# A change to a kernel

A Trainium2 kernel in raw Bass. Each change is traced through the code before it is run; then its result is given, and at the end why.

## The inputs

From the reference program:

~~~python
kernel_name = 'mk_conv_preact_d2_conv_nchw128_r4_6f4025'
_drawn_inputs = setup_inputs
def setup_inputs(seed: int=0):
    np.random.seed(seed)
    _w = jnp.asarray
    def _rec_inputs():
        import jax
        import jax.numpy as jnp
        _gk = jax.random.key(seed)
        x = -7.109e-05 + 0.9999 * jax.random.normal(jax.random.fold_in(_gk, 1), (8, 32, 64, 64), jnp.float32)
        return x
    x = _rec_inputs()
    def _L0_conv_setup():
        import jax, jax.numpy as jnp
        import numpy as np
        B, CIN, COUT, NH, M1, M2, H, W = (8, 32, 32, 1, 32, 32, 64, 64)
        HC = COUT // NH
        key = jax.random.key(seed)
        k1, k2, k3 = jax.random.split(key, 3)
        x = jax.random.normal(k1, (B, CIN, H, W), jnp.float32)
        scales = jnp.asarray(0.01 * 2.0 ** np.arange(NH), jnp.float32)
        weight = jax.random.normal(k2, (NH, HC, HC, M1, M2), jnp.float32) * scales[:, None, None, None, None]
        fc_w = jax.random.normal(k3, (COUT, CIN), jnp.float32) * np.float32(np.sqrt(2.0 / (CIN + COUT)))
        fc_b = jnp.zeros((COUT,), jnp.float32)
        return {'x': x, 'weight': weight, 'fc_w': fc_w, 'fc_b': fc_b}
    _L0_conv_all = _L0_conv_setup()
    _L0_conv_in = {k: v for k, v in _L0_conv_all.items() if k in ('weight', 'fc_w', 'fc_b')}
    del _L0_conv_all
    def _L1_conv_setup():
        import jax, jax.numpy as jnp
        from jax import lax
        import numpy as np
        B, CIN, COUT, H, W = (16, 32, 32, 32, 32)
        K_NUM, KH, KW = (16, 3, 3)
        key = jax.random.key(seed)
        k1, k2, k3 = jax.random.split(key, 3)
        x = jax.random.normal(k1, (B, CIN, H, W), dtype=jnp.float32)
        dft_weight = jax.random.normal(k2, (K_NUM, COUT, CIN, KH, KW, 2), dtype=jnp.float32) * 0.1
        ksm_w = jax.random.normal(k3, (K_NUM, CIN), dtype=jnp.float32) * 0.05
        bias = jnp.zeros((COUT,), dtype=jnp.float32)
        fbm_scale = jnp.ones((1, COUT, 1, 1), dtype=jnp.float32)
        return {'x': x, 'dft_weight': dft_weight, 'ksm_w': ksm_w, 'bias': bias, 'fbm_scale': fbm_scale}
    _L1_conv_all = _L1_conv_setup()
    _L1_conv_in = {k: v for k, v in _L1_conv_all.items() if k in ('dft_weight', 'ksm_w', 'bias', 'fbm_scale')}
    del _L1_conv_all
    return {'x': x, 'L0_conv_weight': _L0_conv_in['weight'], 'L0_conv_fc_w': _L0_conv_in['fc_w'], 'L0_conv_fc_b': _L0_conv_in['fc_b'], 'L1_conv_dft_weight': _L1_conv_in['dft_weight'], 'L1_conv_ksm_w': _L1_conv_in['ksm_w'], 'L1_conv_bias': _L1_conv_in['bias'], 'L1_conv_fbm_scale': _L1_conv_in['fbm_scale']}
def setup_inputs(seed=0):
    import zlib
    import numpy as np
    out = dict(_drawn_inputs(seed))
    spreads = {'L0_conv_fc_b': (0.0, 0.1), 'L1_conv_bias': (0.0, 0.1), 'L1_conv_fbm_scale': (1.0, 0.2)}
    factors = {}
    for name, (base, spread) in spreads.items():
        noise = np.random.default_rng([zlib.crc32(name.encode()), seed]).standard_normal(out[name].shape)
        drawn = base * np.exp(spread * noise) if base else spread * noise
        out[name] = jnp.asarray(drawn.astype(out[name].dtype))
    for name, factor in factors.items():
        out[name] = (out[name] * factor).astype(out[name].dtype)
    return out
~~~

## The kernel

This version passes the check below. Parts that the changes do not touch are left out, as marked.

~~~python
from contextlib import ExitStack
import numpy as np
import concourse.bass as bass
from concourse import mybir
F32 = mybir.dt.float32
ALU = mybir.AluOpType
ACT = mybir.ActivationFunctionType
AX_X = mybir.AxisListType.X
B, C, H, W = 8, 32, 64, 64
M1 = 32
NPIX = H * W
EPS = 1e-5
K_NUM = 16
CLIP = 10.0
SLOTS = 3
WP = W + 2
UB = 16
SIN60 = float(np.sqrt(3.0) / 2)
CONSTS = ["fwd_h", "fwd_w", "pick", "inv_re", "inv_im", "inv_w", "mean_c", "eye", "spread"]
EPS1 = 128 * CONSTS.index("pick") + 96
LATE = 128 * CONSTS.index("inv_re")
MASK4 = 128 * len(CONSTS)
MASKK = MASK4 + 4
NCONST = MASKK + 4
TAP_N = 9 * 32 + 1
DFT_READ = 12
P_FC, P_KSM, P_FCB, P_BIAS, P_SCALE, P_SCALE_ROW = 0, 32, 48, 49, 50, 51
NPARAM = P_SCALE_ROW + 32
def constants():
    th = 2 * np.pi / H
    m = np.arange(M1)
    h = np.arange(H)
    out = np.zeros((128, NCONST), np.float64)
    def put(name, a):
        k = 128 * CONSTS.index(name)
        out[:, k:k + 128] = a.reshape(128, 128)
    a = np.zeros((2, H, 2, 2, 8, 4))
    for p in range(2):
        for mg in range(4):
            t = th * np.outer(h, 8 * mg + np.arange(8))
            a[p, :, 0, p, :, mg] = np.cos(t)
            a[p, :, 1, p, :, mg] = -np.sin(t)
    put("fwd_h", a)
    t = th * np.outer(h, m)
    a = np.zeros((2, W, 2, 2, M1))
    a[0, :, 0, 0], a[0, :, 0, 1] = np.cos(t), -np.sin(t)
    a[1, :, 0, 0], a[1, :, 0, 1] = np.sin(t), np.cos(t)
    put("fwd_w", a)
    for name, (fr, fi) in (("inv_re", (np.cos, lambda t: -np.sin(t))), ("inv_im", (np.sin, np.cos))):
        a = np.zeros((2, 8, 4, 2, 2, H))
        for x in range(2):
            for ml in range(8):
                for mg in range(4):
                    t = th * (8 * mg + ml) * h
                    a[x, ml, mg, 0, x] = fr(t)
                    a[x, ml, mg, 1, x] = fi(t)
        put(name, a)
    a = np.zeros((2, 2, M1, 2, W))
    weight = np.where(m == 0, 1.0, 2.0)[:, None] / NPIX
    for y in range(2):
        a[0, y, :, y] = weight * np.cos(th * np.outer(m, h))
        a[1, y, :, y] = -weight * np.sin(th * np.outer(m, h))
    put("inv_w", a)
    put("mean_c", np.tile(np.eye(32), (4, 4)) / NPIX)
    put("eye", np.tile(np.eye(32), (4, 4)))
    a = np.zeros((128, 4, 32))
    for k in range(K_NUM):
        a[k, k % 4] = 1
        out[k, MASKK + k // 4] = 1
    put("spread", a)
    for j in range(4):
        out[32 * j:32 * j + 32, MASK4 + j] = 1
    a = np.zeros((4, 32, 128))
    for c in range(32):
        a[:, c, [c, 32 + c, 64 + 2 * (c // 2), 65 + 2 * (c // 2)]] = 1 / NPIX
    put("pick", a)
    out[:, EPS1] = EPS
    return out.astype(np.float32)
def spectral_then_attention_conv(nc, x, w_modes, dft_w, params, consts, out):
    with ExitStack() as ctx:
        def sb(name, n):
            return ctx.enter_context(nc.sbuf_tensor(name, [128, n], F32))
        def sem(name):
            return ctx.enter_context(nc.semaphore(name))
        cst = sb("cst", NCONST)
        prm = sb("prm", NPARAM)
        x_buf = sb("x_buf", 4 * C * W)
        t_buf = sb("t_buf", 8192)
        y_buf = sb("y_buf", B * UB * WP)
        w_buf = sb("w_buf", B * (UB + 1) * WP)
        bd_buf = sb("bd_buf", 4096)
        q_buf = sb("q_buf", 4096)
        sq_trash, att_diag = q_buf[:, 0:2048], q_buf[:, 2048:2560]
        r_buf = sb("r_buf", 4096)
        taps = sb("taps", 4 * TAP_N)
        conv_w = [sb(f"conv_w{r}", B * 3 * 32) for r in range(2)]
        fc_diag = sb("fc_diag", 128)
        row_sq = sb("row_sq", 8 * 16)[:].rearrange("p (s c q) -> p s c q", s=4, q=2)
        stat1 = sb("stat1", 8 * 7)
        ones_re, ones_par, picked = sb("ones_re", 128), sb("ones_par", 128), sb("picked", 96)
        bconst = sb("bconst", 2)
        kern = sb("kern", 3 * 288 + 32)
        st2 = sb("st2", 160)
        def const(name):
            k = 128 * CONSTS.index(name)
            return cst[:, k:k + 128]
        mask4 = cst[:, MASK4:MASK4 + 4]
        eye32 = const("eye")[:, 0:32]
        xh = x_buf[:].rearrange("p (s c q w) -> p s c q w", s=4, c=16, q=2)
        xr = x_buf[:].rearrange("p (b u w) -> p b u w", b=B, u=UB)
        t_rows = t_buf[:].rearrange("p (g x h c) -> p g x h c", g=2, x=2, c=C)
        dft_sb = t_buf[:, 0:2304]
        dft_v = bd_buf[:, 0:2304].rearrange("p (r u v k) -> p r u v k", r=2, u=3, v=3)
        dft_t = bd_buf[:, 2304:2304 + 4 * 384].rearrange("p (t n) -> p t n", t=4)
        y_rows = y_buf[:, 0:8192].rearrange("p (b f c) -> p b f c", b=B, c=C)
        xa = y_buf[:].rearrange("p (b u w) -> p b u w", b=B, u=UB)
        xb = w_buf[:].rearrange("p (b u w) -> p b u w", b=B, u=UB + 1)
        modes = w_buf[:, 0:8192].rearrange("p (ml n xo) -> p ml n xo", xo=64, ml=4)
        bd = [t.rearrange("p (g x n b r) -> p g x n b r", n=M1, x=2, b=B, g=4)
              for t in (bd_buf[:], r_buf[:], x_buf[:, 0:4096], x_buf[:, 4096:8192])]
        zn = [t_buf[:, at:at + 512].rearrange("p (n b r) -> p n b r", n=M1, b=B) for at in (2304, 2816)]
        ost = bd_buf[:, 0:2048].rearrange("p (s n) -> p s n", s=2)
        def x_part(k):
            return xh[:, k // 2, 8 * (k % 2):8 * (k % 2) + 8]
        def x_squares(k):
            at = 1024 * (k % 2)
            return q_buf[:, at:at + 1024].rearrange("p (c q w) -> p c q w", q=2, w=W)
        mixed = q_buf[:].rearrange("p (nl b ml g) -> p nl b ml g", nl=8, b=B, ml=8)
        r_modes = r_buf[:].rearrange("p (g o y n) -> p g o y n", g=2, y=2, o=32)
        tap_n = taps[:].rearrange("p (k n) -> p k n", k=4)
        tap = tap_n[:, :, 0:288].rearrange("p k (t i) -> p k t i", t=9)
        cw = [t[:].rearrange("p (b k o) -> p b k o", b=B, k=3) for t in conv_w]
        mean1, var1, std1, rstd1, dc1, tmp1, msq1 = (stat1[:, 8 * k:8 * k + 8] for k in range(7))
        part = st2[:, 0:32].rearrange("p (g s b h) -> p g s b h", g=2, s=2, b=4)
        avg = st2[:, 32:48].rearrange("p (g s b) -> p g s b", g=2, s=2)
        names = ["rowsum", "var", "std", "rstd", "pool", "mdiag", "rdiag", "btot", "t", "centred", "const"]
        g2 = {k: st2[:, 48 + 8 * i:56 + 8 * i].rearrange("p (g b) -> p g b", g=2) for i, k in enumerate(names)}
        rd1, rsum = st2[:, 136:137], st2[:, 137:138]
        soft = sb("soft", 2 * 32)
        scale_row = prm[:, P_SCALE_ROW:P_SCALE_ROW + 32]
        scale_in = sb("scale_in", 32)
        slot = [ctx.enter_context(nc.psum_tensor(f"slot{i}", [128, 1024], F32)) for i in range(SLOTS)]
        small = ctx.enter_context(nc.psum_tensor("small", [128, 512], F32))
        aggp = ctx.enter_context(nc.psum_tensor("aggp", [128, 512], F32))
        stat_bank = aggp, small
        fwd_h_in = sem("fwd_h_in"); cst_in = sem("cst_in"); prm_in = sem("prm_in")
        fwd_w_in = sem("fwd_w_in")
        xh_in = [sem(f"xh_in{k}") for k in range(16)]
# ... lines 149 to 152 left out
        stored = [sem(f"stored{k}") for k in range(2)]
        f1_done = sem("f1_done"); stat_done = sem("stat_done"); f2_done = sem("f2_done")
        mix_done = sem("mix_done"); fc_done = sem("fc_done"); i1_done = sem("i1_done")
        i2_done = sem("i2_done"); sum_done = sem("sum_done"); logits_done = sem("logits_done")
        spread_done = sem("spread_done"); agg_done = sem("agg_done")
        conv_done = sem("conv_done"); bias_done = sem("bias_done")
        sq_ready = sem("sq_ready"); y_act = sem("y_act"); std_ready = sem("std_ready")
        mixed_ready = sem("mixed_ready"); r_act = sem("r_act"); t_act = sem("t_act")
        sq2_ready = sem("sq2_ready"); std2_ready = sem("std2_ready"); exp_ready = sem("exp_ready")
        w1_ready = sem("w1_ready"); out_act = sem("out_act")
        y_dve = sem("y_dve"); sq_used = sem("sq_used"); mixed_dve = sem("mixed_dve")
        var_ready = sem("var_ready"); bd_ready = sem("bd_ready"); fcd_ready = sem("fcd_ready")
        r_dve = sem("r_dve"); t_dve = sem("t_dve"); xa_ready = sem("xa_ready"); out_dve = sem("out_dve")
# ... lines 166 to 170 left out
        dve = sem("dve_done")
        ones_ready = sem("ones_ready"); stat_read = sem("stat_read"); zn_ready = sem("zn_ready"); bd_act = sem("bd_act")
        bd_zero = sem("bd_zero"); w_zero = sem("w_zero"); pool = sem("pool_done"); taps_ready = sem("taps_ready")
        users = [("f2", 0), ("f2", 1)] + [("f1", k) for k in range(8)] + [("f2", 2)]
        users += [("mix", k) for k in range(4)]
        users += [("fc", k) for k in range(4)]
        users += [("i1", k) for k in range(5)] + [("i2", k) for k in range(4)]
        users += [("i1", k) for k in range(5, 8)] + [("i2", k) for k in range(4, 8)]
        users += [("conv", b) for b in range(B)]
        slot_of = {}
        for u in users:
            slot_of[u] = len(slot_of) % SLOTS
        slot_of.update({("f1", k): 2 for k in range(8)})
        slot_of.update({("f2", k): k for k in range(3)})
        slot_of.update({("mix", k): k % 3 for k in range(4)})
        first = users.index(("fc", 0))
        slot_of.update({u: (slot_of["f2", 2] + n) % SLOTS for n, u in enumerate(users[first:])})
        freed = {"f1": lambda k: [(y_act, k + 1), (y_dve, k + 1)],
                 "f2": lambda k: [(bd_ready, 2 * (k + 1))],
                 "mix": lambda k: [(mixed_dve, 2 * k + 2)] if k < 3 else [(mixed_ready, 1), (mixed_dve, 7)],
                 "fc": lambda k: [(r_act, 2 * (k + 1)), (r_dve, 2 * (k + 1))],
                 "i1": lambda k: [(t_act, k + 1), (t_dve, k + 1)],
                 "i2": lambda k: [(xa_ready, 2 * (k + 1))],
                 "conv": lambda k: [(out_act, k + 1), (out_dve, k + 1)]}
        def take_slot(pe, user):
            before = [u for u in users[:users.index(user)] if slot_of[u] == slot_of[user]]
            if before:
                stage, k = before[-1]
                for s, v in freed[stage](k):
                    pe.wait_ge(s, v)
            return slot[slot_of[user]]
        def f2_bank(k, xx):
            if k == 3:
                return (aggp, small)[xx][:]
            return slot[slot_of["f2", k]][:, 512 * xx:512 * xx + 512]
        def mixed_part(ml, xx):
            ps = slot[slot_of["mix", ml]][:, 512 * xx:512 * xx + 512]
            return mixed[:, :, :, 4 * xx + ml, :], ps.rearrange("p (nl b g) -> p nl b g", nl=8, b=B)
        def turned(k, half, g):
            dst = r_modes[:, g].rearrange("p o y (nq nl) -> p y nq o nl", nq=4)[:, :, :, :, 2 * k + half]
            c0 = 512 * half + 256 * g
            return dst, slot[slot_of["fc", k]][:, c0:c0 + 256].rearrange("p (y q o) -> p y q o", y=2, q=4)
        def columns(k, side):
            g, c0 = k // 4, 8 * (k % 4)
            return (t_rows[:, g, :, :, c0 + 4 * side:c0 + 4 * side + 4],
                    slot[slot_of["i1", k]][:, 512 * side:512 * side + 512].rearrange("p (c x h) -> p x h c", c=4, x=2))
        def y_part(k, q):
            s, c0 = k // 2, 16 * (k % 2)
            return (y_rows[:, 2 * s + q, :, c0:c0 + 16],
                    slot[slot_of["f1", k]][:, 512 * q:512 * q + 512].rearrange("p (c f) -> p f c", c=16))
        def load_rows(eng, k, q):
            b, c0 = 2 * (k // 2) + q, 16 * (k % 2)
            eng.dma_start(x_part(k)[:, :, q, :], x[b, c0:c0 + 16].rearrange("(c x) h w -> (x h) c w", x=2)
                          ).then_inc(xh_in[2 * k + q], 16)
        block = ctx.enter_context(nc.Block())
        @block.sync
        def _(sp):
            sp.dma_start(cst[:, 0:128], consts[:, 0:128]).then_inc(fwd_h_in, 16)
            for k in range(8):
                for q in range(2):
                    load_rows(sp, k, q)
                if k == 1:
                    sp.dma_start(cst[:, 128:EPS1 + 1], consts[:, 128:EPS1 + 1]).then_inc(fwd_w_in, 16)
            for ml in range(4):
                sp.dma_start(modes[:, ml].rearrange("p n xo -> p (n xo)"), w_modes[:, ml]).then_inc(modes_in[ml], 16)
                if ml == 1:
                    sp.dma_start(cst[:, LATE:NCONST], consts[:, LATE:NCONST]).then_inc(cst_in, 16)
            sp.dma_start(dft_sb.rearrange("p (k n) -> p k n", k=4),
                         dft_w.rearrange("(kg kl) o i kh kw z -> (kl o) kg (i kh kw z)", kg=4)).then_inc(dft_in, 16)
            sp.dma_start(prm[:], params).then_inc(prm_in, 16)
            sp.wait_ge(f1_done, 16)
            sp.wait_ge(sq_ready, 9)
            for b in (0, 2, 1, 3, 4, 6, 5, 7):
                if b in (0, 4):
                    sp.wait_ge(mix_done, 6 if b == 0 else 8)
                for j in range(4):
                    sp.dma_start(xr[32 * j:32 * j + 32, b],
                                 x[b].rearrange("c (u j) w -> j c u w", j=4)[j]).then_inc(xr_in[2 * (b // 4) + b % 2], 16)
            for n, b in enumerate((0, 2, 1, 3, 4, 6, 5, 7)):
                sp.wait_ge(xa_ready, 4 * (n // 2 + 1))
                sp.dma_start(xb[0:64, b, 1:UB + 1, 1:W + 1], xa[64:128, b, :, 1:W + 1]).then_inc(xb_in[b], 16)
                sp.dma_start(xb[64:128, b, 0:UB, 1:W + 1], xa[0:64, b, :, 1:W + 1]).then_inc(xb_in[b], 16)
            for b in range(B):
                sp.wait_ge(out_act, b + 1)
                parts = 2 if b == B - 1 else 1
                for n in range(parts):
                    if n == parts - 1:
                        sp.wait_ge(out_dve, b + 1)
                    us = slice(UB // parts * n, UB // parts * (n + 1))
                    for j in range(4):
                        sp.dma_start(out[b].rearrange("c (u j) w -> j c u w", j=4)[j, :, us],
                                     ost[32 * j:32 * j + 32, b % 2].rearrange("c (u w) -> c u w", w=W)[:, us]
                                     ).then_inc(stored[b % 2], 16)
            sp.wait_ge(stored[0], 16 * 4 * (B // 2))
            sp.wait_ge(stored[1], 16 * 4 * (B // 2 + 1))
        @block.gpsimd
        def _(gp):
            for n, (ap, value) in enumerate(((ones_re[:], 0.0), (ones_re[0:64], 1.0), (ones_par[:], 0.0),
                                             (ones_par[0:64, 0:128:2], 1.0), (ones_par[64:128, 1:128:2], 1.0))):
                nc.gpsimd.memset(ap, value).then_inc(ones_ready, 1)
                gp.wait_ge(ones_ready, n + 1)
            nc.gpsimd.memset(bd_buf[:], 0.0).then_inc(bd_zero, 1)
            gp.wait_ge(bd_zero, 1)
            nc.gpsimd.memset(r_buf[:], 0.0).then_inc(bd_zero, 1)
            gp.wait_ge(bd_zero, 2)
            nc.gpsimd.memset(conv_w[0][96:128, :], 0.0).then_inc(w_zero, 1)
            gp.wait_ge(w_zero, 1)
            nc.gpsimd.memset(conv_w[1][0:32, :], 0.0).then_inc(w_zero, 1)
            gp.wait_ge(w_zero, 2)
            gp.wait_ge(f1_done, 16)
            gp.wait_ge(sq_ready, 9)
            gp.wait_ge(bd_ready, 1)
            nc.gpsimd.memset(x_buf[:, 0:4096], 0.0).then_inc(bd_zero, 1)
            gp.wait_ge(bd_zero, 3)
            nc.gpsimd.memset(x_buf[:, 4096:8192], 0.0).then_inc(bd_zero, 1)
            gp.wait_ge(bd_zero, 4)
            gp.wait_ge(dft_in, 16)
            gp.wait_ge(mix_done, 2)
            a = dft_sb.rearrange("p (k u v z) -> p z v u k", u=3, v=3, z=2)
            steps = 0
            def step(ins):
                nonlocal steps
                steps += 1
                ins.then_inc(pool, 1)
                gp.wait_ge(pool, steps)
            def tt(o, p, q, op):
                step(nc.gpsimd.tensor_tensor(o, p, q, op))
            def scaled(o, p, f):
                step(nc.gpsimd.tensor_scalar(o, p, f, None, ALU.mult))
            def n3(t):
                return dft_t[:, t, :].rearrange("p (u k) -> p u k", u=3)
            for z in range(2):
                tt(n3(z), a[:, z, 1], a[:, z, 2], ALU.add)
# ... lines 304 to 316 left out
            def row(kh):
                return tap[:, :, 3 * kh:3 * kh + 3, :].rearrange("p k t i -> p t k i")
            def by_kernel(t):
                return t.rearrange("p v (k i) -> p v k i", k=4)
            tt(n3(0), re[:, 1], re[:, 2], ALU.add)
            tt(n3(1), im[:, 1], im[:, 2], ALU.subtract)
# ... lines 323 to 330 left out
        def _(act):
            def copy_y(k):
                act.wait_ge(f1_done, 2 * k + 1)
                act.activation(*y_part(k, 0), ACT.Copy).then_inc(y_act, 1)
            def square_x(k, *qs):
                sq, src = x_squares(k), x_part(k)
                for q in qs:
                    act.wait_ge(xh_in[2 * k + q], 16)
                if len(qs) == 1:
                    sq, src = sq[:, :, qs[0]], src[:, :, qs[0]]
                if k >= 2:
                    act.wait_ge(sq_used, k - 1)
                act.activation(sq, src, ACT.Square).then_inc(sq_ready, 1)
# ... lines 344 to 349 left out
            act.wait_ge(var_ready, 1)
            act.activation(std1, var1, ACT.Sqrt, bias=cst[:, EPS1:EPS1 + 1]).then_inc(std_ready, 1)
            def blocks(n):
                k, xx = divmod(n, 2)
                act.wait_ge(zn_ready, n + 1)
                if k >= 2:
                    act.wait_ge(bd_zero, k + 1)
                for g in range(1, 4):
                    ps = slice(32 * g, 32 * g + 32)
                    ins = act.activation(bd[k][ps, g, xx], zn[n % 2][ps], ACT.Copy)
                ins.then_inc(bd_act, 1)
            act.wait_ge(bd_zero, 2)
# ... lines 362 to 369 left out
            def copy_t(k):
                act.wait_ge(i1_done, k + 1)
                if k == 0:
                    act.wait_ge(pool, DFT_READ)
                act.activation(*columns(k, 0), ACT.Copy).then_inc(t_act, 1)
            def squares(k, n):
                g, x, half = k // 4, (k // 2) % 2, k % 2
                act.wait_ge(xa_ready, 2 * k + 2)
                for y in range(2):
                    if n >= 1:
                        act.wait_ge(sq2_ready, 2 * n - 1 + y)
                    act.activation(sq_trash[:, 512 * y:512 * y + 512].rearrange("p (u w) -> p u w", u=8),
                                   xa[:, 4 * g + 2 * y + x, 8 * half:8 * half + 8, 1:W + 1], ACT.Square,
                                   accum_out=part[:, g, 1, 2 * y + x, half:half + 1]).then_inc(sq2_ready, 1)
            def finish_stats(g):
                act.wait_ge(var2_ready, g + 1)
                act.activation(g2["std"][:, g], g2["var"][:, g], ACT.Sqrt).then_inc(std2_ready, 1)
            def softmax(g):
                z = soft[0:K_NUM, 32 * g:32 * g + 32]
                act.wait_ge(logits_done, g + 1)
                act.activation(z[:, 0:4], small[0:K_NUM, 64:68], ACT.Exp, scale=-1.0 / NPIX).then_inc(exp_ready, 1)
                act.wait_ge(sigmoid_ready, g + 1)
                act.activation(z[:, 12:16], z[:, 8:12], ACT.Exp).then_inc(exp_ready, 1)
            def weights(g):
                act.wait_ge(kern_ready, g + 1)
                kt = kern[:, 576:864]
                for i in range(4):
                    for kh in range(3):
                        j = kh + 1
                        act.activation(conv_w[1][32 * j:32 * j + 32, 96 * (4 * g + i):96 * (4 * g + i) + 96],
                                       kt[32 * i:32 * i + 32, 96 * kh:96 * kh + 96], ACT.Copy).then_inc(w1_ready, 1)
            def out_copy(b):
                act.wait_ge(conv_done, 2 * b + 1)
                if b % 4 == 0:
                    act.wait_ge(bias_ready, b // 4 + 1)
                if b >= 2:
                    act.wait_ge(stored[b % 2], 64 * (b // 2))
                act.activation(ost[:, b % 2, 0:512], slot[slot_of["conv", b]][:, 0:512], ACT.Identity,
                               bias=g2["btot"][:, b // 4, b % 4:b % 4 + 1]).then_inc(out_act, 1)
# ... lines 409 to 429 left out
        def _(v):
            done = 0
            def chain(ins):
                nonlocal done
                done += 1
                ins.then_inc(dve, 1)
                v.wait_ge(dve, done)
            def copy_y(k):
                v.wait_ge(f1_done, 2 * k + 2)
                nc.vector.tensor_copy(*y_part(k, 1)).then_inc(y_dve, 1)
            def sum_squares(k, q=None):
                sq, dst = x_squares(k), row_sq[:, k // 2, 8 * (k % 2):8 * (k % 2) + 8]
                if q is not None:
                    sq, dst = sq[:, :, q], dst[:, :, q]
                v.wait_ge(sq_ready, k + 1 + (q or 0))
                nc.vector.tensor_reduce(dst, sq, AX_X, ALU.add).then_inc(sq_used, 1)
            def pick(s):
                v.wait_ge(stat_done, s + 1)
                nc.vector.tensor_tensor(picked[:], stat_bank[s % 2][:, 0:96], const("pick")[:, 0:96],
                                        ALU.mult).then_inc(stat_read, 1)
                v.wait_ge(stat_read, s + 1)
                nc.vector.tensor_reduce(msq1[:, 2 * s:2 * s + 2], picked[:, 64:96].rearrange("p (c q) -> p q c", q=2),
                                        AX_X, ALU.add)
                chain(nc.vector.tensor_reduce(mean1[:, 2 * s:2 * s + 2], picked[:, 0:64].rearrange("p (b c) -> p b c", b=2),
                                              AX_X, ALU.add))
# ... lines 455 to 498 left out
            for ml in range(4):
                for xx in range(2):
                    if (ml, xx) != (3, 0):
                        v.wait_ge(mix_done, 2 * ml + xx + 1)
                        nc.vector.tensor_copy(*mixed_part(ml, xx)).then_inc(mixed_dve, 1)
            for k in range(4):
                v.wait_ge(fc_done, 2 * k + 2)
                for g in range(2):
                    nc.vector.tensor_copy(*turned(k, 1, g)).then_inc(r_dve, 1)
            def copy_t(k):
                v.wait_ge(i1_done, k + 1 if k < 7 else 9)
                if k == 0:
                    v.wait_ge(pool, DFT_READ)
                nc.vector.tensor_copy(*columns(k, 1)).then_inc(t_dve, 1)
            def add_x(k):
                g, x, half = k // 4, (k // 2) % 2, k % 2
                v.wait_ge(i2_done, k + 1)
                ps = slot[slot_of["i2", k]][:].rearrange("p (u y w) -> p u y w", u=8, y=2)
                for y in range(2):
                    b = 4 * g + 2 * y + x
                    us = slice(8 * half, 8 * half + 8)
                    nc.vector.scalar_tensor_tensor(
                        out=xa[:, b, us, 1:W + 1], in0=ps[:, :, y, :], scalar=mean1[:, b:b + 1],
                        in1=xr[:, b, us, :], op0=ALU.subtract, op1=ALU.add,
                        accum_out=part[:, g, 0, 2 * y + x, half:half + 1]).then_inc(xa_ready, 1)
            def bcast(ap, *shape):
                whole = list(ap.shape) + list(shape)
                for _ in shape:
                    ap = ap.unsqueeze(len(ap.shape))
                return ap.broadcast_to(whole)
            def row_sums(g):
                v.wait_ge(xa_ready, 8 * (g + 1))
                chain(nc.vector.tensor_reduce(g2["rowsum"][:, g], part[:, g, 0], AX_X, ALU.add))
            def variance(g):
                mean, msq = avg[:, g, 0], avg[:, g, 1]
                v.wait_ge(sum_done, g + 1)
                chain(nc.vector.tensor_reduce(avg[:, g], small[:, 32:48].rearrange("p (s b h) -> p s b h", s=2, b=4),
                                              AX_X, ALU.add))
                chain(nc.vector.tensor_tensor(g2["t"][:, g], mean, mean, ALU.mult))
                nc.vector.scalar_tensor_tensor(out=g2["var"][:, g], in0=msq, scalar=EPS, in1=g2["t"][:, g],
                                               op0=ALU.add, op1=ALU.subtract).then_inc(var2_ready, 1)
            def pooled(g):
                chain(nc.vector.scalar_tensor_tensor(out=g2["centred"][:, g], in0=avg[:, g, 0], scalar=-float(NPIX // 4),
                                                     in1=g2["rowsum"][:, g], op0=ALU.mult, op1=ALU.add))
                v.wait_ge(std2_ready, g + 1)
                chain(nc.vector.reciprocal(g2["rstd"][:, g], g2["std"][:, g]))
                nc.vector.tensor_tensor(g2["pool"][:, g], g2["centred"][:, g], g2["rstd"][:, g], ALU.mult).then_inc(pool_ready, 1)
            def scales(g):
                nc.vector.tensor_tensor(g2["mdiag"][:, g], avg[:, g, 0], mask4, ALU.mult).then_inc(mdiag_ready, 1)
                chain(nc.vector.tensor_tensor(g2["rdiag"][:, g], g2["rstd"][:, g], mask4, ALU.mult))
                chain(nc.vector.tensor_reduce(rd1, g2["rdiag"][:, g], AX_X, ALU.add))
                chain(nc.vector.scalar_tensor_tensor(out=g2["const"][:, g], in0=mean1[:, 4 * g:4 * g + 4],
                                                     scalar=bconst[:, 0:1], in1=avg[:, g, 0], op0=ALU.add, op1=ALU.add))
                chain(nc.vector.tensor_scalar(scale_in[:], scale_row, rd1, None, ALU.mult))
            def sigmoid(g):
                z = soft[0:K_NUM, 32 * g:32 * g + 32]
                v.wait_ge(exp_ready, 2 * g + 1)
                chain(nc.vector.tensor_scalar(z[:, 4:8], z[:, 0:4], 1.0, None, ALU.add))
                nc.vector.reciprocal(z[:, 8:12], z[:, 4:8]).then_inc(sigmoid_ready, 1)
            def by_group(g):
                z = soft[0:K_NUM, 32 * g:32 * g + 32]
                v.wait_ge(exp_ready, 2 * g + 2)
                nc.vector.tensor_tensor(z[:, 16:32].rearrange("p (k b) -> p k b", k=4),
                                        z[:, 12:16].unsqueeze(1).broadcast_to([K_NUM, 4, 4]),
                                        cst[0:K_NUM, MASKK:MASKK + 4].unsqueeze(2).broadcast_to([K_NUM, 4, 4]),
                                        ALU.mult).then_inc(num_ready, 1)
            def attention(g):
                v.wait_ge(spread_done, g + 1)
                nc.vector.tensor_tensor(
                    att_diag.rearrange("p (k b o) -> p k b o", b=4, k=4),
                    small[:, 128:144].rearrange("p (k b) -> p k b", k=4).unsqueeze(3).broadcast_to([128, 4, 4, 32]),
                    eye32.unsqueeze(1).unsqueeze(1).broadcast_to([128, 4, 4, 32]), ALU.mult).then_inc(att_ready, 1)
# ... lines 571 to 590 left out
            def pads(g):
                bs = slice(4 * g, 4 * g + 4)
                mean = avg[:, g, 0]
                nc.vector.tensor_copy(xa[:, bs, :, 0:WP:WP - 1], bcast(mean, UB, 2))
                nc.vector.tensor_copy(xb[:, bs, :, 0:WP:WP - 1], bcast(mean, UB + 1, 2))
                nc.vector.tensor_copy(xb[0:64, bs, 0, 1:W + 1], bcast(mean[0:64], W))
                nc.vector.tensor_copy(xb[64:128, bs, UB, 1:W + 1], bcast(mean[64:128], W)).then_inc(pads_ready, 1)
            def bias_total(g):
                v.wait_ge(bias_done, g + 1)
                nc.vector.tensor_tensor(g2["btot"][:, g], g2["const"][:, g], small[:, 160:164],
                                        ALU.subtract).then_inc(bias_ready, 1)
            def out_copy(b):
                v.wait_ge(conv_done, 2 * b + 2)
                if b % 4 == 0:
                    v.wait_ge(bias_ready, b // 4 + 1)
                if b >= 2:
                    v.wait_ge(stored[b % 2], 64 * (b // 2))
                nc.vector.tensor_scalar(ost[:, b % 2, 512:1024], slot[slot_of["conv", b]][:, 512:1024],
                                        g2["btot"][:, b // 4, b % 4:b % 4 + 1], None, ALU.add).then_inc(out_dve, 1)
            for k in range(5):
# ... lines 611 to 633 left out
            bias_total(0)
            variance(1)
            pooled(1)
            scales(1)
            pads(1)
            out_copy(0)
            sigmoid(1)
            by_group(1)
            attention(1)
            out_copy(1)
            kernels(1)
            out_copy(2)
            bias_total(1)
            for b in range(3, B):
                out_copy(b)
        @block.tensor
        def _(pe):
            def f1(k):
                ps = slot[slot_of["f1", k]]
                for q in range(2):
                    pe.wait_ge(xh_in[2 * k + q], 16)
                    if k:
                        pe.wait_ge((y_act, y_dve)[q], k)
                    for i in range(8):
                        col = 512 * q + 64 * i
                        for ri in range(2):
                            last = pe.matmul(ps[64 * ri:64 * ri + 64, col:col + 64], x_part(k)[:, i, q, :],
                                             const("fwd_h")[:, 64 * ri:64 * ri + 64], start=True, stop=True)
                    last.then_inc(f1_done, 1)
            def sums(s):
                pe.wait_ge(y_act, 2 * s + 2)
                pe.wait_ge(y_dve, 2 * s + 2)
                if s >= 2:
                    pe.wait_ge(stat_read, s - 1)
                pe.matmul(stat_bank[s % 2][:, 0:64], ones_re[:], y_rows[:, 2 * s:2 * s + 2, 0, :], start=True, stop=True)
                pe.wait_ge(sq_used, 2 * s + 2 if s < 3 else 9)
                pe.matmul(stat_bank[s % 2][:, 64:96], ones_par[:], row_sq[:, s].rearrange("p c q -> p (c q)"),
                          start=True, stop=True).then_inc(stat_done, 1)
            def f2_part(k, xx, s):
                ps = f2_bank(k, xx)
                ml = 4 * xx + k
                for b in (2 * s, 2 * s + 1):
                    col = 64 * b
                    for h in range(2):
                        f = 4 * ml + 2 * h
                        last = pe.matmul(ps[64 * h:64 * h + 64, col:col + 64],
                                         y_rows[:, b, f:f + 2, :].rearrange("w g c -> w (g c)"), const("fwd_w")[:, 0:64],
                                         start=True, stop=True)
                if s == 3:
                    last.then_inc(f2_done, 1)
            def f2(k):
                if k == 2:
                    take_slot(pe, ("f2", k))
                for xx in range(2):
                    if k == 3:
                        pe.wait_ge(stat_read, 3 + xx)
                    for s in range(4):
                        f2_part(k, xx, s)
            def pair(k, s):
                f2_part(k, 0, s)
                f2_part(k, 1, s)
            def mix(ml):
                ps = take_slot(pe, ("mix", ml))
                pe.wait_ge(bd_ready, 2 * (ml + 1))
                pe.wait_ge(bd_act, 2 * (ml + 1))
                pe.wait_ge(modes_in[ml], 16)
                for xx in range(2):
                    for nl in range(8):
                        col = 512 * xx + 64 * nl
                        for nq in range(4):
                            n = 8 * nq + nl
                            last = pe.matmul(ps[32 * nq:32 * nq + 32, col:col + 64], modes[:, ml, n, 32 * xx:32 * xx + 32],
                                             bd[ml][:, :, xx, n].rearrange("p g b r -> p b g r"), start=True, stop=True)
                    last.then_inc(mix_done, 1)
            def fc(k):
                ps = take_slot(pe, ("fc", k))
                for half in range(2):
                    for bb in range(4):
                        last = pe.matmul(ps[:, 512 * half + 128 * bb:512 * half + 128 * bb + 128],
                                         mixed[:, 2 * k + half, 2 * bb:2 * bb + 2].rearrange("p b m g -> p (b m g)"),
                                         fc_diag[:], start=True, stop=True)
                    last.then_inc(fc_done, 1)
            def i1(k):
                ps = take_slot(pe, ("i1", k))
                g, c0 = k // 4, 8 * (k % 4)
                for i in range(8):
                    for ri, matrix in ((0, "inv_re"), (1, "inv_im")):
                        last = pe.matmul(ps[64 * ri:64 * ri + 64, 128 * i:128 * i + 128],
                                         r_modes[:, g, c0 + i].rearrange("p y n -> p (y n)"), const(matrix),
                                         start=True, stop=True)
                    if k == 7 and i == 3:
                        last.then_inc(i1_done, 1)
                last.then_inc(i1_done, 1)
            def i2(k, bank):
                ps = take_slot(pe, ("i2", k)) if bank == 0 else slot[slot_of["i2", k]]
                g, x, u0 = k // 4, (k // 2) % 2, 8 * (k % 2)
                for u in range(4 * bank, 4 * bank + 4):
                    h = 4 * (u0 + u)
                    last = pe.matmul(ps[:, 128 * u:128 * u + 128],
                                     t_rows[:, g, x, h:h + 4, :].rearrange("p j c -> p (j c)"), const("inv_w"),
                                     start=True, stop=True)
                if bank == 1:
                    last.then_inc(i2_done, 1)
            def sum_rows(g):
                pe.wait_ge(xa_ready, 8 * (g + 1))
                pe.wait_ge(sq2_ready, 8 * (g + 1))
                if g:
                    pe.wait_ge(bias_ready, g)
                pe.matmul(small[:, 32:48], const("mean_c"), part[:, g].rearrange("p s b h -> p (s b h)"),
                          start=True, stop=True).then_inc(sum_done, 1)
            def logits(g):
                pe.wait_ge(pool_ready, g + 1)
                pe.matmul(small[0:K_NUM, 64:68], prm[:, P_KSM:P_KSM + K_NUM], g2["pool"][:, g], start=True,
                          stop=True).then_inc(logits_done, 1)
            def spread(g):
                pe.wait_ge(num_ready, g + 1)
                pe.matmul(small[:, 128:144], const("spread")[0:K_NUM], soft[0:K_NUM, 32 * g + 16:32 * g + 32],
                          start=True, stop=True).then_inc(spread_done, 1)
            def aggregate(g):
                pe.wait_ge(att_ready, g + 1)
                if g == 0:
                    pe.wait_ge(taps_ready, 1)
                for kg in range(4):
                    last = pe.matmul(aggp[:, 0:TAP_N], att_diag[:, 128 * kg:128 * kg + 128], tap_n[:, kg],
                                     start=(kg == 0), stop=(kg == 3))
                last.then_inc(agg_done, 1)
            def mean_through_kernels(g):
                pe.wait_ge(ksum_ready, g + 1)
                pe.wait_ge(mdiag_ready, g + 1)
                for j in range(4):
                    last = pe.matmul(small[32 * j:32 * j + 32, 160:164], kern[:, 864:896], g2["mdiag"][:, g],
                                     start=True, stop=True)
                last.then_inc(bias_done, 1)
            def conv(b, half):
                if half == 0:
                    g = b // 4
                    if b % 4 == 0:
                        pe.wait_ge(w_zero, 2)
                        pe.wait_ge(pads_ready, g + 1)
                    pe.wait_ge(w0_ready, 3 * (b + 1))
                    pe.wait_ge(w1_ready, 3 * (b + 1))
                    pe.wait_ge(xb_in[b], 32)
                    take_slot(pe, ("conv", b))
                ps = slot[slot_of["conv", b]]
                u0 = 8 * half
                for kw in range(3):
                    for j, (r, src, u) in enumerate(((1, xb, u0), (0, xa, u0), (1, xa, u0), (0, xb, u0 + 1))):
                        last = pe.matmul(ps[32 * j:32 * j + 32, 512 * half:512 * half + 512], cw[r][:, b, kw, :],
                                         src[:, b, u:u + 8, kw:kw + W], start=(kw == 0), stop=(kw == 2))
                last.then_inc(conv_done, 1)
            pe.wait_ge(fwd_h_in, 16)
            for k in range(3):
                f1(k)
            pe.wait_ge(fwd_w_in, 16)
            pe.wait_ge(ones_ready, 5)
            sums(0)
            pair(0, 0)
            f1(3)
            f1(4)
            sums(1)
            pair(0, 1)
            f1(5)
            f1(6)
            sums(2)
            pair(0, 2)
            f1(7)
            for s in range(3):
                pair(1, s)
            sums(3)
            pair(0, 3)
            pair(1, 3)
            f2(2)
            f2(3)
            for ml in range(4):
                mix(ml)
            pe.wait_ge(fcd_ready, 1)
            for k in range(4):
                if k == 0:
                    pe.wait_ge(mixed_ready, 1)
                    pe.wait_ge(mixed_dve, 7)
                    pe.wait_ge(cst_in, 16)
                fc(k)
            pe.wait_ge(r_act, 7)
            pe.wait_ge(r_dve, 7)
            for k in range(4):
                i1(k)
            pe.wait_ge(r_act, 8)
            pe.wait_ge(r_dve, 8)
            i1(4)
            pe.wait_ge(t_act, 4)
            pe.wait_ge(t_dve, 4)
            for k in range(4):
# ... lines 826 to 836 left out
            i2(5, 0)
            spread(0)
            i2(5, 1)
            aggregate(0)
# ... lines 841 to 849 left out
            conv(1, 1)
            spread(1)
            conv(2, 0)
            aggregate(1)
# ... lines 854 to 860 left out
_OUT = (B, C, H, W)
def kernel(**inputs):
    import concourse.bacc as bacc
    from concourse.bass_utils import run_bass_kernel_spmd as run
    def array(name):
        return np.ascontiguousarray(np.asarray(inputs[name]))
    scale = array("L1_conv_fbm_scale").reshape(C)
    params = np.concatenate([array("L0_conv_fc_w").T, array("L1_conv_ksm_w").T, array("L0_conv_fc_b").reshape(C, 1),
                             array("L1_conv_bias").reshape(C, 1), scale.reshape(C, 1), np.tile(scale, (C, 1))], axis=1)
    modes = array("L0_conv_weight")[0].reshape(C, C, 4, 2, 4, M1).transpose(2, 0, 4, 5, 3, 1).reshape(128, 4, 2048)
    arrays = {"x": array("x"), "w_modes": np.ascontiguousarray(modes), "dft_w": array("L1_conv_dft_weight"),
              "params": np.tile(params, (4, 1)), "consts": constants()}
    nc = bacc.Bacc("TRN2", target_bir_lowering=False, num_devices=1)
    args = [nc.dram_tensor(n, a.shape, F32, kind="ExternalInput").ap() for n, a in arrays.items()]
    out = nc.dram_tensor("out", _OUT, F32, kind="ExternalOutput").ap()
    spectral_then_attention_conv(nc, *args, out)
    r = run(nc, [arrays], core_ids=[0])
    return r.results[0]["out"]
~~~

## The check

Each version is built for the chip and then run in the instruction-level simulator with its race detector on. The run must end, and the outputs must be finite and agree with the reference within bounds. A version can fail by a data race, a semaphore race, a deadlock, NaN or inf, wrong values, a read of memory that it has not written, or a refusal by the build. The simulator fills memory that was never written with NaN and refuses most reads of bytes that still belong to an earlier tile.

## Change 1, to the kernel above

~~~diff
--- before.py
+++ after.py
@@ -16,7 +16,7 @@
 WP = W + 2
 UB = 16
 SIN60 = float(np.sqrt(3.0) / 2)
-CONSTS = ["fwd_h", "fwd_w", "pick", "inv_re", "inv_im", "inv_w", "mean_c", "eye", "spread"]
+CONSTS = ["fwd_h", "fwd_re", "fwd_im", "pick", "inv_re", "inv_im", "inv_w", "mean_c", "eye", "spread"]
 EPS1 = 128 * CONSTS.index("pick") + 96
 LATE = 128 * CONSTS.index("inv_re")
 MASK4 = 128 * len(CONSTS)
@@ -35,17 +35,17 @@
         k = 128 * CONSTS.index(name)
         out[:, k:k + 128] = a.reshape(128, 128)
     a = np.zeros((2, H, 2, 2, 8, 4))
-    for p in range(2):
-        for mg in range(4):
-            t = th * np.outer(h, 8 * mg + np.arange(8))
-            a[p, :, 0, p, :, mg] = np.cos(t)
-            a[p, :, 1, p, :, mg] = -np.sin(t)
+    for mg in range(4):
+        t = th * np.outer(h, 8 * mg + np.arange(8))
+        a[:, :, 0, 0, :, mg] = np.cos(t)
+        a[:, :, 0, 1, :, mg] = -np.sin(t)
     put("fwd_h", a)
     t = th * np.outer(h, m)
-    a = np.zeros((2, W, 2, 2, M1))
-    a[0, :, 0, 0], a[0, :, 0, 1] = np.cos(t), -np.sin(t)
-    a[1, :, 0, 0], a[1, :, 0, 1] = np.sin(t), np.cos(t)
-    put("fwd_w", a)
+    for name, (fr, fi) in (("fwd_re", (np.cos, lambda t: -np.sin(t))), ("fwd_im", (np.sin, np.cos))):
+        a = np.zeros((2, W, 2, 2, M1))
+        for q in range(2):
+            a[q, :, q, 0], a[q, :, q, 1] = fr(t), fi(t)
+        put(name, a)
     for name, (fr, fi) in (("inv_re", (np.cos, lambda t: -np.sin(t))), ("inv_im", (np.sin, np.cos))):
         a = np.zeros((2, 8, 4, 2, 2, H))
         for x in range(2):
@@ -97,7 +97,7 @@
         fc_diag = sb("fc_diag", 128)
         row_sq = sb("row_sq", 8 * 16)[:].rearrange("p (s c q) -> p s c q", s=4, q=2)
         stat1 = sb("stat1", 8 * 7)
-        ones_re, ones_par, picked = sb("ones_re", 128), sb("ones_par", 128), sb("picked", 96)
+        ones, ones_par, picked = sb("ones", 128), sb("ones_par", 128), sb("picked", 96)
         bconst = sb("bconst", 2)
         kern = sb("kern", 3 * 288 + 32)
         st2 = sb("st2", 160)
@@ -112,7 +112,7 @@
         dft_sb = t_buf[:, 0:2304]
         dft_v = bd_buf[:, 0:2304].rearrange("p (r u v k) -> p r u v k", r=2, u=3, v=3)
         dft_t = bd_buf[:, 2304:2304 + 4 * 384].rearrange("p (t n) -> p t n", t=4)
-        y_rows = y_buf[:, 0:8192].rearrange("p (b f c) -> p b f c", b=B, c=C)
+        y_rows = y_buf[:, 0:8192].rearrange("p (s f c) -> p s f c", s=4, c=C)
         xa = y_buf[:].rearrange("p (b u w) -> p b u w", b=B, u=UB)
         xb = w_buf[:].rearrange("p (b u w) -> p b u w", b=B, u=UB + 1)
         modes = w_buf[:, 0:8192].rearrange("p (ml n xo) -> p ml n xo", xo=64, ml=4)
@@ -214,10 +214,10 @@
             g, c0 = k // 4, 8 * (k % 4)
             return (t_rows[:, g, :, :, c0 + 4 * side:c0 + 4 * side + 4],
                     slot[slot_of["i1", k]][:, 512 * side:512 * side + 512].rearrange("p (c x h) -> p x h c", c=4, x=2))
-        def y_part(k, q):
-            s, c0 = k // 2, 16 * (k % 2)
-            return (y_rows[:, 2 * s + q, :, c0:c0 + 16],
-                    slot[slot_of["f1", k]][:, 512 * q:512 * q + 512].rearrange("p (c f) -> p f c", c=16))
+        def y_part(k, parity):
+            c0 = 16 * (k % 2) + parity
+            return (y_rows[:, k // 2, :, c0:c0 + 15:2],
+                    slot[slot_of["f1", k]][:, 512 * parity:512 * parity + 512].rearrange("p (c f) -> p f c", c=8))
         def load_rows(eng, k, q):
             b, c0 = 2 * (k // 2) + q, 16 * (k % 2)
             eng.dma_start(x_part(k)[:, :, q, :], x[b, c0:c0 + 16].rearrange("(c x) h w -> (x h) c w", x=2)
@@ -225,7 +225,7 @@
         block = ctx.enter_context(nc.Block())
         @block.sync
         def _(sp):
-            sp.dma_start(cst[:, 0:128], consts[:, 0:128]).then_inc(fwd_h_in, 16)
+            sp.dma_start(cst[:, 0:64], consts[:, 0:64]).then_inc(fwd_h_in, 16)
             for k in range(8):
                 for q in range(2):
                     load_rows(sp, k, q)
@@ -265,8 +265,8 @@
             sp.wait_ge(stored[1], 16 * 4 * (B // 2 + 1))
         @block.gpsimd
         def _(gp):
-            for n, (ap, value) in enumerate(((ones_re[:], 0.0), (ones_re[0:64], 1.0), (ones_par[:], 0.0),
-                                             (ones_par[0:64, 0:128:2], 1.0), (ones_par[64:128, 1:128:2], 1.0))):
+            for n, (ap, value) in enumerate(((ones[:], 1.0), (ones_par[:], 0.0), (ones_par[0:64, 0:128:2], 1.0),
+                                             (ones_par[64:128, 1:128:2], 1.0))):
                 nc.gpsimd.memset(ap, value).then_inc(ones_ready, 1)
                 gp.wait_ge(ones_ready, n + 1)
             nc.gpsimd.memset(bd_buf[:], 0.0).then_inc(bd_zero, 1)
@@ -652,33 +652,35 @@
                 ps = slot[slot_of["f1", k]]
                 for q in range(2):
                     pe.wait_ge(xh_in[2 * k + q], 16)
-                    if k:
-                        pe.wait_ge((y_act, y_dve)[q], k)
-                    for i in range(8):
-                        col = 512 * q + 64 * i
-                        for ri in range(2):
-                            last = pe.matmul(ps[64 * ri:64 * ri + 64, col:col + 64], x_part(k)[:, i, q, :],
-                                             const("fwd_h")[:, 64 * ri:64 * ri + 64], start=True, stop=True)
-                    last.then_inc(f1_done, 1)
+                if k:
+                    pe.wait_ge(y_act, k)
+                    pe.wait_ge(y_dve, k)
+                for i in range(8):
+                    for parity in range(2):
+                        col, rows = 512 * parity + 64 * i, slice(64 * parity, 64 * parity + 64)
+                        for q in range(2):
+                            last = pe.matmul(ps[64 * q:64 * q + 64, col:col + 64], x_part(k)[rows, i, q, :],
+                                             const("fwd_h")[rows, 0:64], start=True, stop=True)
+                        if i == 7:
+                            last.then_inc(f1_done, 1)
             def sums(s):
                 pe.wait_ge(y_act, 2 * s + 2)
                 pe.wait_ge(y_dve, 2 * s + 2)
                 if s >= 2:
                     pe.wait_ge(stat_read, s - 1)
-                pe.matmul(stat_bank[s % 2][:, 0:64], ones_re[:], y_rows[:, 2 * s:2 * s + 2, 0, :], start=True, stop=True)
+                for q in range(2):
+                    rows = slice(64 * q, 64 * q + 64)
+                    pe.matmul(stat_bank[s % 2][:, 32 * q:32 * q + 32], ones[rows], y_rows[rows, s, 0, :], start=True, stop=True)
                 pe.wait_ge(sq_used, 2 * s + 2 if s < 3 else 9)
                 pe.matmul(stat_bank[s % 2][:, 64:96], ones_par[:], row_sq[:, s].rearrange("p c q -> p (c q)"),
                           start=True, stop=True).then_inc(stat_done, 1)
             def f2_part(k, xx, s):
                 ps = f2_bank(k, xx)
                 ml = 4 * xx + k
-                for b in (2 * s, 2 * s + 1):
-                    col = 64 * b
-                    for h in range(2):
-                        f = 4 * ml + 2 * h
-                        last = pe.matmul(ps[64 * h:64 * h + 64, col:col + 64],
-                                         y_rows[:, b, f:f + 2, :].rearrange("w g c -> w (g c)"), const("fwd_w")[:, 0:64],
-                                         start=True, stop=True)
+                for ri, matrix in enumerate(("fwd_re", "fwd_im")):
+                    f = 32 * ri + 4 * ml
+                    last = pe.matmul(ps[:, 128 * s:128 * s + 128], y_rows[:, s, f:f + 4, :].rearrange("w g c -> w (g c)"),
+                                     const(matrix), start=(ri == 0), stop=(ri == 1))
                 if s == 3:
                     last.then_inc(f2_done, 1)
             def f2(k):
@@ -785,23 +787,15 @@
             for k in range(3):
                 f1(k)
             pe.wait_ge(fwd_w_in, 16)
-            pe.wait_ge(ones_ready, 5)
-            sums(0)
-            pair(0, 0)
-            f1(3)
-            f1(4)
-            sums(1)
-            pair(0, 1)
-            f1(5)
-            f1(6)
-            sums(2)
-            pair(0, 2)
-            f1(7)
-            for s in range(3):
+            pe.wait_ge(ones_ready, 4)
+            for s in range(4):
+                if s:
+                    f1(2 * s + 1)
+                if s in (1, 2):
+                    f1(2 * s + 2)
+                sums(s)
+                pair(0, s)
                 pair(1, s)
-            sums(3)
-            pair(0, 3)
-            pair(1, 3)
             f2(2)
             f2(3)
             for ml in range(4):
~~~

### Trace

1. The diff, in order.
- `CONSTS`: `fwd_w` is replaced by `fwd_re` and `fwd_im`, so `EPS1`, `LATE`, `MASK4` and `NCONST` all move by 128 columns.
- `constants()`: `fwd_h` holds 64 useful columns for both parities, and there are two new 128-column matrices.
- `ones_re` is renamed `ones`, 128 columns.
- `y_rows` becomes (s f c), with partitions (q w).
- `y_part` is indexed by parity, with step 2 in c.
- The first load is `cst[:, 0:64]`.
- The memsets drop from five to four on `ones_ready`.
- `f1` uses 64-row operands, one bank per parity, and both y waits come first.
- `sums` has two 64-row matmuls into `stat_bank`.
- `f2_part` has two accumulating 128-row matmuls.
- The PE order of `sums` and `pair` changes.

2. Constants. `pick` is index 3, so `EPS1` = 384 + 96 = 480 and the second load is 128:481. It brings `fwd_re`, `fwd_im` and pick columns 0 to 95. `LATE` = 512 and `NCONST` = 1280 + 8 = 1288, so the late load is 512:1288. Columns 64:128 are never loaded, and the only printed read of `fwd_h` is `const("fwd_h")[rows, 0:64]`. Every new byte read has a writer. The wait `fwd_w_in` stands before the first `pair`.

3. Space. In words: 1288 cst, 83 prm, 8192 x, 8192 t, 8448 y, 8976 w, 12288 for bd, q and r, 1156 taps, 1536 conv_w, 128 fc_diag, 128 row_sq, 56 stat1, 352 for ones, par and picked, 2 bconst, 896 kern, 160 st2, 64 soft, 32 scale_in. The sum is 51977 words, or 207,908 bytes. The Trainium skill's SBUF page gives about 208 KiB usable, or 212,992. It fits by about 5,000 bytes, with little room for padding needed.

4. Are `ones` and its count right? Memset `ones[:]` = 1.0 gives 1, then `ones_par` gives 2, 3 and 4. PE waits `ones_ready` 4. No printed line still names `ones_re`. Closed.

5. `f1` values. Rows 64p to 64p+63 hold parity p over h. `fwd_h` columns are 0:32 cos and 32:64 -sin, ordered 4*ml+mg. The matmul has K=64, M=64 (w), N=64. Output partitions are 64q+w and columns 512*parity+64*i+f. For i=0, parity 1, q=1: partitions 64:128, columns 512:576. For i=7, parity 1: 960:1024. All lie inside the slot.

6. `f1` row tiles. Do different row tiles meet in one bank? Rows 0:64 write only columns 0:512 (bank 0), and rows 64:128 write only 512:1024 (bank 1). Within a bank, q=0 and q=1 are different column tiles on different quadrants. There is no meeting here.

7. `f1_done`. At i=7, parity 0 increments after q=1, and parity 1 does the same, so chunk k ends at 2k+2. ACT waits 2k+1 and reads bank 0, whose matmuls are complete by the in-order completion that the skill's TensorE page gives. DVE waits 2k+2 and reads bank 1. For k=7 these are 15 and 16, and the later waits on `f1_done` 16 still meet. Reuse of slot 2 is guarded by `y_act` k and `y_dve` k.

8. `y_part`. For k=7, parity 1: c0=17, slice 17:32:2, giving 17..31, eight entries. The source is (c f) with c=8, so both sides are [128, 64, 8]. Channel 16*(k%2)+2i+parity matches the load's (c x). ACT and DVE write alternate 4-byte elements and share no bytes.

9. Could the joined y waits deadlock? ACT copy k now needs DVE copy k-1 done. The early schedules of ACT and DVE are partly left out (lines 344 to 349 and 455 to 498). The printed waits show copies in chunk order and no cycle. Nothing printed supports a hang.

10. `f2_part`. For s=1, k=0, xx=1: ml=4, f=16 (re) then f=48 (im), stationary (g c)=128 columns, columns 128:256 of the bank. The pair start/stop is closed before the next group in that bank. Re contributes (cos, -sin) and im contributes (sin, cos), which is the right complex product. Output partition is 32*mg+c and column is 64*(2s+q)+(ri n), as the readers had before. At s=3 each part increments `f2_done` once, in the same k, xx order.

11. PE order. f1(0..2), sums(0), pairs; f1(3), f1(4), sums(1); f1(5), f1(6), sums(2); f1(7), sums(3). The order of f1 against sums is what it was. Only `pair(1, s)` moved, into slot 1, which has no earlier user. `f2(2)` still takes slot 2 after `y_act` 8 and `y_dve` 8, and `f2(3)` keeps `stat_read` 3 and 4.

12. `sums` values. For q=0, `ones[0:64]` against `y_rows[0:64, s, 0, :]` gives batch 2s in columns 0:32. For q=1, rows 64:128 give batch 2s+1 in columns 32:64. f=0 is the cosine at frequency 0, so the total matches `mean1`.

13. `sums` row tiles. Does the question of step 6 hold here? At s=0 the first matmul takes operands at partitions 0:64 and writes `aggp` partitions 0:128, columns 0:32. The next takes operands at 64:128 and writes `aggp` partitions 0:128, columns 32:64. This is one bank, all four quadrants, two different row tiles of 64 rows, with no semaphore or other instruction between them. Disjoint columns do not help: the skill's PSUM page says row tiles may not access one bank at the same time, that software must synchronise them, and that the measured collision is per bank and quadrant, raised from 4 fp32 columns up. Here each has 32. Queue order does not close it either, since matmuls on different row tiles run concurrently by the TensorE page. The pair recurs at s=1 (`small`), s=2 and s=3.

14. Neighbours. The third matmul, on `ones_par`, is a full 128-row one in the same bank. DVE's `pick` waits `stat_done` and later `sums` waits `stat_read`, so no other engine enters the bank.

15. Weighing. Layouts, counts, loads and space hold. The one unclosed place is the adjacent row-tile pair in `sums`, present on every schedule and first met at `sums(0)`. If it is not reported, the values come out right and nothing else printed stops the version. The forecast is a PSUM bank conflict between the two `ones[rows]` matmuls.

Verdict before the run: it fails with a data race (chance of passing: 42 in 100).

### Result

The version failed with a data race.

~~~text
PsumBankConflict: PSUM bank conflict (core 0): PE WRITE(aggp) and the earlier PE WRITE(aggp) both use PSUM bank 7, partitions 0-31, and nothing orders them: the earlier instruction is PE instruction #97 and engine PE is only synchronized with PE instructions through #64. PSUM collision: two Tensor Engine matmuls from different row tiles (stationary operands at SBUF partitions 0 and 64, tiling mode 64x128) write the same PSUM bank quadrant (partitions 0-127 and 0-127) without ordering. The PE array runs different row tiles of one tiling mode concurrently; on trn2 this is NRT error 1004 (PSUM_COLLISION) at 4 or more fp32 columns per matmul and silently wrong sums at 1-2 columns.
Prior Instruction I-935 :  PE Matmult wait:S[y_dve]>=2 out=[dt.float32@aggp_set:[[512, 128], [1, 32]]] in=[dt.float32@y_buf_set:[[8448, 64], [1, 32]], dt.float32@ones_set:[[128, 64], [1, 128]]] start_tensor_calc=True stop_tensor_calc=True tile_size=(64, 128) tile_position=(0, 0) 
Current Instruction I-936 :  PE Matmult out=[dt.float32@aggp_set+32:[[512, 128], [1, 32]]] in=[dt.float32@y_buf_set+540672:[[8448, 64], [1, 32]], dt.float32@ones_set+8192:[[128, 64], [1, 128]]] start_tensor_calc=True stop_tensor_calc=True tile_size=(64, 128) tile_position=(64, 0) 
~~~

## Trying a fix

Step 13 found it. Instructions I-935 and I-936 are the q=0 and q=1 matmuls of `sums(0)`: row tiles (0, 0) and (64, 0), 32 columns each, both in `aggp`, bank 7. Full 128-row masks remove the row tiles and still separate the batches.

~~~diff
--- before.py
+++ after.py
@@ -98,5 +98,5 @@
         row_sq = sb("row_sq", 8 * 16)[:].rearrange("p (s c q) -> p s c q", s=4, q=2)
         stat1 = sb("stat1", 8 * 7)
-        ones, ones_par, picked = sb("ones", 128), sb("ones_par", 128), sb("picked", 96)
+        ones, ones_par, picked = sb("ones", 256), sb("ones_par", 128), sb("picked", 96)
         bconst = sb("bconst", 2)
         kern = sb("kern", 3 * 288 + 32)
@@ -266,5 +266,6 @@
         @block.gpsimd
         def _(gp):
-            for n, (ap, value) in enumerate(((ones[:], 1.0), (ones_par[:], 0.0), (ones_par[0:64, 0:128:2], 1.0),
+            for n, (ap, value) in enumerate(((ones[:], 0.0), (ones[0:64, 0:128], 1.0), (ones[64:128, 128:256], 1.0),
+                                             (ones_par[:], 0.0), (ones_par[0:64, 0:128:2], 1.0),
                                              (ones_par[64:128, 1:128:2], 1.0))):
                 nc.gpsimd.memset(ap, value).then_inc(ones_ready, 1)
@@ -670,6 +671,6 @@
                     pe.wait_ge(stat_read, s - 1)
                 for q in range(2):
-                    rows = slice(64 * q, 64 * q + 64)
-                    pe.matmul(stat_bank[s % 2][:, 32 * q:32 * q + 32], ones[rows], y_rows[rows, s, 0, :], start=True, stop=True)
+                    pe.matmul(stat_bank[s % 2][:, 32 * q:32 * q + 32], ones[:, 128 * q:128 * q + 128],
+                              y_rows[:, s, 0, :], start=True, stop=True)
                 pe.wait_ge(sq_used, 2 * s + 2 if s < 3 else 9)
                 pe.matmul(stat_bank[s % 2][:, 64:96], ones_par[:], row_sq[:, s].rearrange("p c q -> p (c q)"),
@@ -788,5 +789,5 @@
                 f1(k)
             pe.wait_ge(fwd_w_in, 16)
-            pe.wait_ge(ones_ready, 4)
+            pe.wait_ge(ones_ready, 6)
             for s in range(4):
                 if s:
~~~

All matmuls of `sums` now take 128 rows, so no two row tiles meet at any s; each mask multiplies the other batch by zero. Six memsets match the wait for 6. The space total rises by 512 bytes to 208,420, below about 208 KiB. The remaining risk is a later fault, such as the joined y waits against left-out ACT and DVE lines, which the first stop could have hidden. Chance of passing: 80 in 100.

The patched version passed the check.

The pass confirms that the patch cures the fault in the simulator; the patched version was not run on a chip. The joined y waits with the left-out ACT and DVE lines caused no failure there. The patch gives up the 64-row operands of `sums` and takes 128 more words in `ones`; the new `f1`, `f2_part` and PE order stay. No other printed place needs the same mend, since `f1` gives each row tile its own bank and `spread`, the only other printed matmul of fewer than 128 rows, uses one row tile.

## Why change 1 failed

The deciding rule is in the message and in the Trainium skill's PSUM page: different row tiles may not write one bank × quadrant together, and disjoint columns give no protection. Before the change one matmul with `ones_re[:]` used all 128 rows, so no second row tile existed.

A chip would be harmed: the page measured error 1004 on trn2 at this width. This kernel was not run on a chip.

The trace in hindsight. The forecast was right, though its chance of 42 in 100 left the outcome nearly open. Step 13 decided it. The recount agrees with steps 2 and 3: 51977 words are 207,908 bytes, about 5,000 below about 208 KiB, `EPS1` is 480 and `NCONST` is 1288. Step 9 rested partly on left-out lines of ACT and DVE. The patched version keeps the joined y waits and the new `f1`, `f2_part` and matmul order, and it passed, so the doubt of step 9 is settled for the simulator. Its larger `ones` adds 512 bytes and still built, which also settles step 3.

To carry over. When a full-height matmul is split into halves by operand partition, check whether halves that start at different SBUF partitions write the same PSUM bank and quadrant with nothing ordering them, even at disjoint columns.
